# A change to a kernel

A Trainium2 kernel in Tile for eight cores. Each change is traced through the code before it is run; then its result is given, and at the end why.

## The inputs

From the reference program:

~~~python
kernel_name = 'mk_macaron_d2_jaxref_r4_62ea2a'
~~~

The reference program's inputs, by name, type and shape, before any split over the cores:

~~~text
L0_attn_x: bfloat16 [2, 2048, 256]
L0_attn_Wq: bfloat16 [256, 256]
L0_attn_Wk: bfloat16 [256, 256]
L0_attn_Wv: bfloat16 [256, 256]
L0_attn_Wo: bfloat16 [256, 256]
L0_ffn_gate_w: bfloat16 [2, 256]
L0_ffn_w1: bfloat16 [2, 256, 1024]
L0_ffn_b1: bfloat16 [2, 1024]
L0_ffn_w2: bfloat16 [2, 1024, 256]
L0_ffn_b2: bfloat16 [2, 256]
L0_ffn_sw1: bfloat16 [256, 1024]
L0_ffn_sb1: bfloat16 [1024]
L0_ffn_sw2: bfloat16 [1024, 256]
L0_ffn_sb2: bfloat16 [256]
L1_attn_W_qkv: bfloat16 [256, 256]
L1_attn_W_o: bfloat16 [256, 256]
L1_ffn_w_gate: bfloat16 [704, 256]
L1_ffn_w_up: bfloat16 [704, 256]
L1_ffn_w_down: bfloat16 [256, 704]
~~~

## The kernel

This version passes the check below. Lines that stand in the diff are not repeated here, as marked.

~~~python
import concourse.bass as bass
from concourse import mybir
F32 = mybir.dt.float32
BF = mybir.dt.bfloat16
U16 = mybir.dt.uint16
A = mybir.AluOpType
AF = mybir.ActivationFunctionType
AX = mybir.AxisListType
PSUM = bass.MemoryType.PSUM
RG = [list(range(8))]
ALL8 = ("core_a", "core_b", "hbm")
def input_shard_spec():
    return {
        "L0_attn_x": (None, ALL8, None),
        "L1_ffn_w_gate": (ALL8, None),
        "L1_ffn_w_up": (ALL8, None),
        "L1_ffn_w_down": (ALL8, None),
    }
class K:
    def __init__(self, tc, ins, outs):
        self.tc, self.nc, self.ins, self.out = tc, tc.nc, ins, outs[0]
        self.flip = 0
    def evac(self, out, in_):
        self.flip ^= 1
        if self.flip:
            self.nc.vector.tensor_copy(out, in_)
        else:
            self.nc.scalar.copy(out, in_)
    def bcast(self, dst, src, pattern, rearrange=False):
        with self.tc.collective(replica_groups=RG, shared_outs=[dst], sems=1) as cc:
            (recv,) = cc.sems
            kw = {"rearrange": pattern} if rearrange else {"repeat": pattern}
            inc = cc.remote_dma_broadcast_einops(dst, src, remote_sem=recv, **kw)
            cc.wait_inc(recv, inc, acquire=[dst])
    def setup(self):
        nc, ins, cp = self.nc, self.ins, self.cp
        v, g = nc.vector, nc.gpsimd
        self.x = []
        for b in range(2):
            xb = cp.tile([128, 2, 256], BF, name=f"xin{b}")
            nc.sync.dma_start(out=xb[:], in_=ins["L0_attn_x"][b].rearrange("(t p) f -> p t f", p=128))
            self.x.append(xb)
        gw = cp.tile([128, 2, 256], BF, name="gw")
        nc.scalar.dma_start(out=gw[:], in_=ins["L0_ffn_gate_w"][:, :].unsqueeze(0).to_broadcast([128, 2, 256]))
        bl = cp.tile([24, 128], BF, name="bl")
        nc.scalar.dma_start(out=bl[0:8, :], in_=ins["L0_ffn_sb1"][:].rearrange("(c p) -> c p", p=128))
        nc.scalar.dma_start(out=bl[8:24, :], in_=ins["L0_ffn_b1"][:, :].rearrange("e (c p) -> (e c) p", p=128))
        self.w1 = cp.tile([128, 3, 2, 1024], BF, name="w1")
        self.w2 = cp.tile([128, 24, 256], BF, name="w2")
        nc.sync.dma_start(out=self.w1[:, 0], in_=ins["L0_ffn_sw1"][:, :].rearrange("(k p) h -> p k h", p=128))
        for e in range(2):
            nc.sync.dma_start(out=self.w1[:, 1 + e], in_=ins["L0_ffn_w1"][e].rearrange("(k p) h -> p k h", p=128))
        nc.scalar.dma_start(out=self.w2[:, 0:8], in_=ins["L0_ffn_sw2"][:, :].rearrange("(c p) d -> p c d", p=128))
        for e in range(2):
            nc.scalar.dma_start(out=self.w2[:, 8 + 8 * e:16 + 8 * e], in_=ins["L0_ffn_w2"][e].rearrange("(c p) d -> p c d", p=128))
        b2 = cp.tile([128, 3, 256], BF, name="b2")
        nc.scalar.dma_start(out=b2[:, 0:2], in_=ins["L0_ffn_b2"][:, :].unsqueeze(0).to_broadcast([128, 2, 256]))
        nc.scalar.dma_start(out=b2[:, 2], in_=ins["L0_ffn_sb2"][:].unsqueeze(0).to_broadcast([128, 256]))
        wl = {}
        for k, n in enumerate(("L0_attn_Wk", "L0_attn_Wv", "L0_attn_Wq", "L0_attn_Wo", "L1_attn_W_qkv", "L1_attn_W_o")):
            if k % 2 == 0:
                wt = self.wk.tile([128, 2, 512], BF, name="wt", tag="E", bufs=3)
            wl[n] = wt[:, k % 2].rearrange("p (c i) -> p c i", c=2)
            nc.sync.dma_start(out=wl[n], in_=ins[n][:, :].rearrange("(c p) i -> p c i", p=128))
        self.wl = wl
        wgu = cp.tile([88, 2, 256], BF, name="wgu")
        nc.sync.dma_start(out=wgu[:, 0], in_=ins["L1_ffn_w_gate"][:, :])
        nc.sync.dma_start(out=wgu[:, 1], in_=ins["L1_ffn_w_up"][:, :])
        wdn = cp.tile([32, 704], BF, name="wdn")
        nc.sync.dma_start(out=wdn[:], in_=ins["L1_ffn_w_down"][:, :])
        self.wgu_l, self.wdn_l = wgu, wdn
        idn = cp.tile([128, 128], BF, name="idn")
        g.memset(idn[:], 0.0)
        g.affine_select(idn[:], idn[:], pattern=[[-1, 128]], compare_op=A.not_equal, fill=1.0, base=0, channel_multiplier=1)
        self.idn = idn
        ex = cp.tile([128, 2], F32, name="ex")
        g.memset(ex[:], -0.5)
        self.ex = ex
# ... lines 79 to 85 stand in the diff
        hb = cp.tile([128, 256], F32, name="hb")
        g.tensor_tensor(hb[:], b2[:, 0], b2[:, 1], A.add)
        g.tensor_tensor(hb[:], hb[:], b2[:, 2], A.add)
        g.tensor_scalar(hb[:], hb[:], 0.5, None, A.mult)
        self.hb = hb
    def setup2(self):
        nc, cp = self.nc, self.cp
        v, g = nc.vector, nc.gpsimd
        cm = cp.tile([128, 128], BF, name="cm")
        g.memset(cm[:], 1.0)
        g.affine_select(cm[:], cm[:], pattern=[[1, 128]], compare_op=A.is_ge, fill=0.0, base=0, channel_multiplier=-1)
        self.cm = cm
        sm = cp.tile([128, 16, 17], BF, name="sm")
        g.memset(sm[:], 1.0)
        for fc in range(2):
            w = sm[:, fc * 8:fc * 8 + 8, :]
# ... lines 102 to 107 stand in the diff
        g.affine_select(pmt[:], pmt[:], pattern=[[-16, 8]], compare_op=A.is_ge, fill=0.0, base=0, channel_multiplier=1)
        g.affine_select(pmt[:], pmt[:], pattern=[[16, 8]], compare_op=A.is_ge, fill=0.0, base=15, channel_multiplier=-1)
        for q in range(2):
            v.tensor_reduce(pm[:, q:q + 1], pmt[:].rearrange("p (a q) -> p q a", q=2)[:, q], AX.X, A.add)
        self.pm = pm
        tab = cp.tile([128, 8, 8], F32, name="tab")
        g.memset(tab[:], 0.0)
        for r in range(1, 8):
            g.memset(tab[:, r, 0:r], 1.0)
        pid = nc.vector.partition_id()
        w8 = cp.tile([128, 8], F32, name="w8")
        v.tensor_copy(w8[:], tab[:].rearrange("p a b -> p (a b)")[:, bass.ds(pid * 8, 8)])
        wi = cp.tile([128, 8, 128], BF, name="wi")
# ... lines 121 to 126 stand in the diff
        self.wqkv1 = cp.tile([128, 2, 256], BF, name="wqkv1")
        self.wo1 = cp.tile([128, 2, 256], BF, name="wo1")
        dst = {
            "L0_attn_Wk": self.wkv[:, :, 0:256], "L0_attn_Wv": self.wkv[:, :, 256:512], "L0_attn_Wq": self.wq[:],
# ... lines 131 to 156 stand in the diff
        nc.vector.tensor_copy(dt[:, 0:5], p[:, 0:160].rearrange("p (a b) -> p a b", b=32))
        nc.vector.tensor_copy(dt[0:64, 5], p[0:64, 160:192])
        self.gT = cp.tile([128, 8, 4, 88], BF, name="gT")
# ... lines 160 to 190 stand in the diff
        mv = wk.tile([128, 2, 2], F32, name="ln_mv", bufs=4)
        ve = wk.tile([128, 2], F32, name="ln_ve", bufs=2)
        rs = wk.tile([128, 2], F32, name="ln_rs", bufs=4)
        for t in range(2):
            nc.vector.bn_stats(st[:, t], x[:, t])
            nc.vector.bn_aggr(mv[:, t], st[:, t])
# ... lines 197 to 210 stand in the diff
        x = self.x[b]
# ... lines 212 to 283 stand in the diff
                nc.tensor.matmul(st[:, fc * 136:fc * 136 + 136], ktok[:, t, fc * 128:fc * 128 + 128],
                                 va[:, t, fc * 8:fc * 8 + 8].rearrange("p h d -> p (h d)"),
                                 start=(t == 0 and fc == 0), stop=True, skip_group_check=True)
# ... lines 287 to 337 stand in the diff
                                 skip_group_check=True)
            for fc in range(2):
                cs = slice(fc * 136, fc * 136 + 136)
                qt = qT[:, fc, t * 128:t * 128 + 128]
                if t == 1:
                    nc.tensor.matmul(o[:, cs], qt, sb[:, 0, cs], start=False, stop=True, skip_group_check=True)
                nc.tensor.matmul(o[:, cs], qt, pb[:, cs], start=False, stop=True, skip_group_check=True)
            ov = o[:, 0:272].rearrange("p (h d) -> p h d", d=17)
            den = wk.tile([128, 16], F32, name="den", bufs=2)
            v.tensor_scalar(den[:], ov[:, :, 16], 1e-6, None, A.max)
            v.reciprocal(den[:], den[:])
# ... lines 349 to 417 stand in the diff
        mv, rs = self.ln_stats(x)
        xn = wk.tile([128, 2, 256], BF, name="xn", bufs=3)
# ... lines 420 to 439 stand in the diff
            s.copy(self.XT[b][1][32:48, c * 1024:c * 1024 + 1024], p[32:48, :])
        yield
# ... lines 442 to 555 stand in the diff
~~~

## The check

Each version is built for the chip and then run in the instruction-level simulator with its race detector on. The run must end, and the outputs must be finite and agree with the reference within bounds. A version can fail by a data race, a semaphore race, a deadlock, NaN or inf, wrong values, a read of memory that it has not written, or a refusal by the build. The simulator fills memory that was never written with NaN and refuses most reads of bytes that still belong to an earlier tile. Tile gives a tile its slot at its first write; tiles of one tag take their slots in the order in which the code first writes them, while other ready work may be reordered; a deadlock over slots is found when the kernel is built. The race detector takes semaphore waits and drains, with what follows from them, as order. Queue order serves between TensorE's matmuls and transposes, except in the row-tile case below; on another engine it does not order a compute instruction's write after an earlier compute instruction's read, whatever the distance. It also counts as data races, when nothing orders them, two engines on one PSUM bank and 32-partition quadrant, reads included; two matmuls from different row tiles of one tiling mode into one bank and quadrant; and two Pool instructions in which different Q7 cores both read or both write the same 16 partitions, the cores being counted from each operand's start partition. A wait on an engine's compute instruction covers its earlier compute instructions. Most reads of SBUF or PSUM bytes last written under another tensor's name are refused, padding included.

## Change 1, to the kernel above

~~~diff
--- before.py
+++ after.py
@@ -79,7 +79,7 @@
         gd = cp.tile([128, 256], F32, name="gd")
         v.tensor_tensor(gd[:], gw[:, 1], gw[:, 0], A.subtract)
         self.gd = gd
-        pb = self.ps.tile([128, 1024], BF, name="tp", bufs=2)
+        pb = self.psum("mB", BF)
         nc.tensor.transpose(pb[:, 0:24], bl[:], idn[0:24, 0:24])
         self.b1 = cp.tile([128, 24], F32, name="b1")
         v.tensor_copy(self.b1[:], pb[:, 0:24])
@@ -102,6 +102,7 @@
             g.affine_select(w, w, pattern=[[-16, 8], [0, 17]], compare_op=A.is_ge, fill=0.0, base=0, channel_multiplier=1)
             g.affine_select(w, w, pattern=[[16, 8], [0, 17]], compare_op=A.is_ge, fill=0.0, base=15, channel_multiplier=-1)
         self.sm = sm
+        yield
         pm = cp.tile([128, 2], F32, name="pm")
         pmt = cp.tile([128, 8], F32, name="pmt")
         g.memset(pmt[:], 1.0)
@@ -121,6 +122,7 @@
         for r in range(8):
             v.tensor_scalar(wi[:, r], self.idn[:], w8[:, r:r + 1], None, A.mult)
         self.wi = wi
+        yield
         self.wkv = cp.tile([128, 2, 512], BF, name="wkv")
         self.wq = cp.tile([128, 2, 256], BF, name="wq")
         self.wo = cp.tile([128, 2, 256], BF, name="wo")
@@ -131,26 +133,26 @@
             "L0_attn_Wo": self.wo[:], "L1_attn_W_qkv": self.wqkv1[:], "L1_attn_W_o": self.wo1[:],
         }
         for n, d in dst.items():
-            p = self.ps.tile([128, 1024], BF, name="tp", bufs=2)
+            p = self.psum("mB", BF)
             for ic in range(2):
                 for oc in range(2):
                     nc.tensor.transpose(p[:, ic * 256 + oc * 128: ic * 256 + oc * 128 + 128],
                                         self.wl[n][:, oc, ic * 128:ic * 128 + 128], self.idn[:])
             self.evac(d, p[:, 0:512].rearrange("p (a b) -> p a b", a=2))
-    def fp4_weights(self):
-        nc, cp, wk = self.nc, self.cp, self.wk
+            yield
+        wk = self.wk
         gq = wk.tile([88, 512], BF, name="gq", tag="ET", bufs=3)
-        self.quant(self.wgu_l[:].rearrange("p a b -> p (a b)"), gq[:], 88, 512, "h")
+        yield from self.quant(self.wgu_l[:].rearrange("p a b -> p (a b)"), gq[:], 88, 512)
         dq = wk.tile([32, 704], BF, name="dq", tag="ET", bufs=3)
-        self.quant(self.wdn_l[:], dq[:], 32, 704, "h")
+        yield from self.quant(self.wdn_l[:], dq[:], 32, 704)
         gt = cp.tile([128, 4, 88], BF, name="gt")
-        p = self.ps.tile([128, 1024], BF, name="tp", bufs=2)
+        p = self.psum("mB", BF)
         for k in range(4):
             nc.tensor.transpose(p[:, k * 128:k * 128 + 88], gq[:, k * 128:(k + 1) * 128], self.idn[0:88, 0:88])
         nc.vector.tensor_copy(gt[:], p[:, 0:512].rearrange("p (a b) -> p a b", a=4)[:, :, 0:88])
         dt = cp.tile([128, 6, 32], BF, name="dt")
         nc.gpsimd.memset(dt[:, 5], 0.0)
-        p = self.ps.tile([128, 1024], BF, name="tp", bufs=2)
+        p = self.psum("mB", BF)
         for k in range(6):
             n = 128 if k < 5 else 64
             nc.tensor.transpose(p[0:n, k * 32:k * 32 + 32], dq[:, k * 128:k * 128 + n], self.idn[0:32, 0:32])
@@ -160,31 +162,38 @@
         self.dT = cp.tile([128, 8, 6, 32], BF, name="dT")
         self.bcast(self.gT[:], gt[:], "R p a b -> S p R a b")
         self.bcast(self.dT[:], dt[:], "R p a b -> S p R a b")
-    def quant(self, h, out, np_, n, tag):
+        yield
+    def psum(self, tag, dt=F32):
+        bufs = {"mA": 2, "mB": 2, "tA": 2, "acc": 2}[tag]
+        n = 512 if dt == F32 else 1024
+        return self.ps.tile([128, n], dt, name="ps_" + tag, tag=tag, bufs=bufs)
+    def quant(self, h, out, np_, n):
         nc, wk = self.nc, self.wk
         v = nc.vector
         nb = n // 16
         C = 1.5 * 2.0 ** 22
         blk = lambda ap: ap.rearrange("p (n k) -> p n k", k=16)
-        am = wk.tile([128, nb], F32, name="q_am" + tag, bufs=2)[0:np_]
+        am = wk.tile([128, nb], F32, name="q_am", bufs=2)[0:np_]
         v.tensor_reduce(am, blk(h), AX.X, A.max, apply_absolute_value=True)
-        s = wk.tile([128, nb], F32, name="q_s" + tag, bufs=2)[0:np_]
+        s = wk.tile([128, nb], F32, name="q_s", bufs=2)[0:np_]
         v.tensor_scalar(s, am, 1.0 / 6.0, 1e-12, A.mult, A.max)
-        rs = wk.tile([128, nb], F32, name="q_rs" + tag, bufs=2)[0:np_]
+        rs = wk.tile([128, nb], F32, name="q_rs", bufs=2)[0:np_]
         v.reciprocal(rs, s)
-        ns = wk.tile([128, nb], F32, name="q_ns" + tag, bufs=2)[0:np_]
+        ns = wk.tile([128, nb], F32, name="q_ns", bufs=2)[0:np_]
         v.tensor_scalar(ns, s, -1.0, None, A.mult)
-        z = wk.tile([128, n], F32, name="q_z" + tag, bufs=2)[0:np_]
+        z = wk.tile([128, n], F32, name="q_z", bufs=2)[0:np_]
         v.tensor_tensor(blk(z), blk(h), rs.unsqueeze(2).to_broadcast([np_, nb, 16]), A.mult)
-        y = wk.tile([128, n], BF, name="q_y" + tag, bufs=2)[0:np_]
+        y = wk.tile([128, n], BF, name="q_y", bufs=2)[0:np_]
         nc.scalar.mul(y, z, 2.0 ** 22)
+        yield
         yi = y.bitcast(U16)
         v.tensor_scalar(yi, yi, 0x7F80, 0x0040, A.bitwise_and, A.bitwise_or)
-        u = wk.tile([128, n], F32, name="q_u" + tag, bufs=2)[0:np_]
+        u = wk.tile([128, n], F32, name="q_u", bufs=2)[0:np_]
         v.scalar_tensor_tensor(u, y, C, z, A.max, A.add)
-        d = wk.tile([128, n], BF, name="q_d" + tag, bufs=2)[0:np_]
+        d = wk.tile([128, n], BF, name="q_d", bufs=2)[0:np_]
         v.scalar_tensor_tensor(d, y, C, u, A.max, A.subtract)
         nc.gpsimd.tensor_tensor(blk(out), blk(d), ns.unsqueeze(2).to_broadcast([np_, nb, 16]), A.mult)
+        yield
     def ln_stats(self, x):
         nc, wk = self.nc, self.wk
         st = wk.tile([128, 2, 6], F32, name="ln_st", bufs=2)
@@ -197,14 +206,18 @@
         nc.vector.tensor_scalar(ve[:], mv[:, :, 1], 1e-5, None, A.add)
         nc.gpsimd.tensor_tensor(rs[:], ve[:], self.ex[:], A.pow)
         return mv, rs
-    def transpose2(self, dst, src):
+    def transpose2(self, dst, src, tag, eng="v"):
         nc = self.nc
-        p = self.ps.tile([128, 1024], BF, name="tp", bufs=2)
+        p = self.psum(tag, BF)
         for kc in range(2):
             for t in range(2):
                 nc.tensor.transpose(p[:, kc * 256 + t * 128:kc * 256 + t * 128 + 128],
                                     src[:, t, kc * 128:kc * 128 + 128], self.idn[:])
-        self.evac(dst, p[:, 0:512].rearrange("p (a b) -> p a b", a=2))
+        pv = p[:, 0:512].rearrange("p (a b) -> p a b", a=2)
+        if eng == "v":
+            nc.vector.tensor_copy(dst, pv)
+        else:
+            nc.scalar.copy(dst, pv)
     def ffn0(self, b):
         nc, wk = self.nc, self.wk
         v = nc.vector
@@ -212,72 +225,75 @@
         mv, rs = self.ln_stats(x)
         gs = wk.tile([128, 2], F32, name="gs", bufs=2)
         junk = wk.tile([128, 256], F32, name="junk", bufs=1)
+        xT = wk.tile([128, 3, 2, 256], BF, name="xT", bufs=2)
+        sc = wk.tile([128, 3, 2], F32, name="sc", bufs=2)
+        def variant(e, r):
+            xn = wk.tile([128, 2, 256], BF, name="xn", bufs=3)
+            for t in range(2):
+                v.tensor_scalar(xn[:, t], x[:, t], mv[:, t, 0:1], r[:, t:t + 1], A.subtract, A.mult)
+            self.transpose2(xT[:, e], xn, "tA", "s" if e == 1 else "v")
+        variant(0, rs)
+        yield
         for t in range(2):
             v.scalar_tensor_tensor(junk[:], x[:, t], mv[:, t, 0:1], self.gd[:], A.subtract, A.mult, accum_out=gs[:, t:t + 1])
-        sc = wk.tile([128, 3, 2], F32, name="sc", bufs=2)
         v.scalar_tensor_tensor(sc[:, 2], gs[:], 0.0, rs[:], A.is_gt, A.mult)
         v.tensor_tensor(sc[:, 1], rs[:], sc[:, 2], A.subtract)
-        v.tensor_copy(sc[:, 0], rs[:])
-        xb = wk.tile([128, 2, 256], F32, name="xb", tag="xo", bufs=5)
+        variant(1, sc[:, 1])
+        yield
+        variant(2, sc[:, 2])
+        yield
+        xb = wk.tile([128, 2, 256], F32, name="xb", tag="xo", bufs=6)
         for t in range(2):
             nc.gpsimd.tensor_tensor(xb[:, t], x[:, t], self.hb[:], A.add)
-        xT = wk.tile([128, 3, 2, 256], BF, name="xT", bufs=2)
-        for e in range(3):
-            xn = wk.tile([128, 2, 256], BF, name="xn", bufs=3)
-            for t in range(2):
-                v.tensor_scalar(xn[:, t], x[:, t], mv[:, t, 0:1], sc[:, e, t:t + 1], A.subtract, A.mult)
-            self.transpose2(xT[:, e], xn)
-        yield
         hT = wk.tile([128, 24, 256], BF, name="hT", tag="big", bufs=2)
         for e in range(3):
-            for q in range(2):
-                m = self.ps.tile([128, 4, 256], F32, name="mm", bufs=2)
-                for j in range(4):
-                    hc = q * 4 + j
+            for q in range(4):
+                m = self.psum("mA")
+                for j in range(2):
+                    hc = q * 2 + j
                     for kc in range(2):
-                        nc.tensor.matmul(m[:, j], self.w1[:, e, kc, hc * 128:hc * 128 + 128], xT[:, e, kc],
+                        nc.tensor.matmul(m[:, j * 256:j * 256 + 256], self.w1[:, e, kc, hc * 128:hc * 128 + 128], xT[:, e, kc],
                                          start=kc == 0, stop=kc == 1)
-                for j in range(4):
-                    c = e * 8 + q * 4 + j
-                    if j % 2:
-                        v.tensor_scalar(hT[:, c], m[:, j], self.b1[:, c:c + 1], 0.0, A.add, A.max)
+                for j in range(2):
+                    c = e * 8 + q * 2 + j
+                    if j:
+                        v.tensor_scalar(hT[:, c], m[:, 256:512], self.b1[:, c:c + 1], 0.0, A.add, A.max)
                     else:
-                        nc.scalar.activation(hT[:, c], m[:, j], AF.Relu, bias=self.b1[:, c:c + 1])
+                        nc.scalar.activation(hT[:, c], m[:, 0:256], AF.Relu, bias=self.b1[:, c:c + 1])
                 yield
-        xo = wk.tile([128, 2, 256], F32, name="xo", tag="xo", bufs=5)
-        for t in range(2):
-            a = self.ps.tile([128, 512], F32, name="acc", bufs=2)
+        xo = wk.tile([128, 2, 256], F32, name="xo", tag="xo", bufs=6)
+        for t in range(2):
+            a = self.psum("acc")
             for c in range(24):
                 nc.tensor.matmul(a[:, 0:256], hT[:, c, t * 128:t * 128 + 128], self.w2[:, c], start=c == 0, stop=c == 23)
+                if c % 8 == 7:
+                    yield
             v.scalar_tensor_tensor(xo[:, t], a[:, 0:256], 0.5, xb[:, t], A.mult, A.add)
-            yield
         self.x[b] = xo
-    def attn0_kv(self, b):
+    def attn0(self, b):
         nc, wk = self.nc, self.wk
         v, s = nc.vector, nc.scalar
         x = self.x[b]
-        S = self.a0[b] = {}
         mv, rs = self.ln_stats(x)
         xn = wk.tile([128, 2, 256], BF, name="xn", bufs=3)
         for t in range(2):
             v.tensor_scalar(xn[:, t], x[:, t], mv[:, t, 0:1], rs[:, t:t + 1], A.subtract, A.mult)
         xT = wk.tile([128, 2, 256], BF, name="xTa", bufs=2)
-        self.transpose2(xT[:], xn)
+        self.transpose2(xT[:], xn, "mB", "s")
         yield
         ktok = wk.tile([128, 2, 256], BF, name="ktok", bufs=2)
         va = self.va[b]
-        m = self.ps.tile([128, 2, 512], F32, name="mm", bufs=2)
-        for t in range(2):
+        for t in range(2):
+            m = self.psum("mB")
             for kc in range(2):
-                nc.tensor.matmul(m[:, t], xT[:, kc, t * 128:t * 128 + 128], self.wkv[:, kc], start=kc == 0, stop=kc == 1)
-        mn = wk.tile([128, 2, 256], F32, name="mn", tag="mnx", bufs=2)
-        v.tensor_scalar(mn[:], m[:, :, 0:256], 0.0, None, A.min)
-        s.activation(mn[:], mn[:], AF.Exp)
-        v.scalar_tensor_tensor(ktok[:], m[:, :, 0:256], 0.0, mn[:], A.max, A.add)
-        for t in range(2):
-            s.copy(va[:, t, :, 0:16], m[:, t, 256:512].rearrange("p (h d) -> p h d", d=16))
-        yield
-        st = self.ps.tile([128, 512], F32, name="acc", bufs=2)
+                nc.tensor.matmul(m[:], xT[:, kc, t * 128:t * 128 + 128], self.wkv[:, kc], start=kc == 0, stop=kc == 1)
+            mn = wk.tile([128, 256], F32, name="mn1", bufs=2)
+            v.tensor_scalar(mn[:], m[:, 0:256], 0.0, None, A.min)
+            s.activation(mn[:], mn[:], AF.Exp)
+            s.copy(va[:, t, :, 0:16], m[:, 256:512].rearrange("p (h d) -> p h d", d=16))
+            v.scalar_tensor_tensor(ktok[:, t], m[:, 0:256], 0.0, mn[:], A.max, A.add)
+            yield
+        st = self.psum("mB")
         sb = wk.tile([128, 2, 272], BF, name="sb", bufs=2)
         for t in range(2):
             for fc in range(2):
@@ -287,51 +303,48 @@
             v.tensor_tensor(sb[:, t], st[:, 0:272], self.sm[:].rearrange("p h d -> p (h d)"), A.mult)
         sg = wk.tile([128, 8, 272], BF, name="sg", tag="net", bufs=2)
         self.bcast(sg[:], sb[:, 1], "R p f -> S p R f")
-        S["sb"], S["sg"], S["xT"] = sb, sg, xT
+        yield
         kT = wk.tile([128, 2, 256], BF, name="kT", bufs=2)
-        self.transpose2(kT[:], ktok)
-        m = self.ps.tile([128, 4, 256], F32, name="mm", bufs=2)
+        self.transpose2(kT[:], ktok, "mB", "s")
+        m = self.psum("mB")
         for fc in range(2):
             for kc in range(2):
-                nc.tensor.matmul(m[:, fc], self.wq[:, kc, fc * 128:fc * 128 + 128], xT[:, kc], start=kc == 0, stop=kc == 1)
-        mn = wk.tile([128, 2, 256], F32, name="mn", tag="mnx", bufs=2)
-        v.tensor_scalar(mn[:], m[:, 0:2], 0.0, None, A.min)
+                nc.tensor.matmul(m[:, fc * 256:fc * 256 + 256], self.wq[:, kc, fc * 128:fc * 128 + 128], xT[:, kc],
+                                 start=kc == 0, stop=kc == 1)
+        mn = wk.tile([128, 512], F32, name="mn", tag="mnx", bufs=2)
+        v.tensor_scalar(mn[:], m[:], 0.0, None, A.min)
         s.activation(mn[:], mn[:], AF.Exp)
+        yield
         qT = wk.tile([128, 2, 256], BF, name="qT", bufs=2)
-        v.scalar_tensor_tensor(qT[:], m[:, 0:2], 0.0, mn[:], A.max, A.add)
+        v.scalar_tensor_tensor(qT[:].rearrange("p a b -> p (a b)"), m[:], 0.0, mn[:], A.max, A.add)
         qm = wk.tile([128, 2, 2, 256], BF, name="qm", bufs=2)
         for q in range(2):
             v.tensor_scalar(qm[:, :, q], qT[:], self.pm[:, q:q + 1], None, A.mult)
-        S["kT"], S["qT"], S["qm"] = kT, qT, qm
-        yield
-    def attn0_out(self, b):
-        nc, wk = self.nc, self.wk
-        v, s = nc.vector, nc.scalar
-        S = self.a0[b]
-        kT, qT, qm, sb, va = S["kT"], S["qT"], S["qm"], S["sb"], self.va[b]
+        yield
         Am = wk.tile([128, 2, 4, 4, 128], BF, name="Am", tag="big", bufs=2)
         for t in range(2):
             for gp in range(2):
-                m = self.ps.tile([128, 2, 512], F32, name="mm", bufs=2)
+                ms = [self.psum("mB") for _ in range(2)]
                 for fc in range(2):
                     for gg in range(2):
                         g = gp * 2 + gg
-                        nc.tensor.matmul(m[:, gg, fc * 256:fc * 256 + 256].rearrange("p (a b) -> p a b", a=2),
+                        nc.tensor.matmul(ms[gg][:, fc * 256:fc * 256 + 256].rearrange("p (a b) -> p a b", a=2),
                                          kT[32 * g:32 * g + 32, fc, t * 128:t * 128 + 128],
                                          qm[32 * g:32 * g + 32, fc, :, t * 128:t * 128 + 128], start=True, stop=True,
                                          skip_group_check=True)
-                v.tensor_tensor(Am[:, t, gp * 2:gp * 2 + 2].rearrange("p a b i -> p (a b) i"),
-                                m[:].rearrange("p a (b i) -> p (a b) i", i=128),
-                                self.cm[:].unsqueeze(1).to_broadcast([128, 8, 128]), A.mult)
+                for gg in range(2):
+                    v.tensor_tensor(Am[:, t, gp * 2 + gg], ms[gg][:].rearrange("p (b i) -> p b i", i=128),
+                                    self.cm[:].unsqueeze(1).to_broadcast([128, 4, 128]), A.mult)
                 yield
-        pp = self.ps.tile([128, 512], F32, name="acc", bufs=2)
+        pp = self.psum("mB")
         for r in range(8):
-            nc.tensor.matmul(pp[:, 0:272], self.wi[:, r], S["sg"][:, r], start=r == 0, stop=r == 7)
+            nc.tensor.matmul(pp[:, 0:272], self.wi[:, r], sg[:, r], start=r == 0, stop=r == 7)
         pb = wk.tile([128, 272], BF, name="pb", bufs=2)
-        v.tensor_copy(pb[:], pp[:, 0:272])
-        xo = wk.tile([128, 2, 256], F32, name="xo", tag="xo", bufs=5)
-        for t in range(2):
-            o = self.ps.tile([128, 512], F32, name="acc", bufs=2)
+        s.copy(pb[:], pp[:, 0:272])
+        yield
+        xo = wk.tile([128, 2, 256], F32, name="xo", tag="xo", bufs=6)
+        for t in range(2):
+            o = self.psum("mB")
             for h in range(16):
                 fc, g, q = h // 8, (h % 8) // 2, h % 2
                 nc.tensor.matmul(o[:, h * 17:h * 17 + 17], Am[:, t, g, fc * 2 + q], va[:, t, h], start=h == 0, stop=True,
@@ -349,69 +362,86 @@
             on = wk.tile([128, 256], BF, name="on", bufs=2)
             v.tensor_tensor(on[:].rearrange("p (h d) -> p h d", d=16), ov[:, :, 0:16],
                             den[:].unsqueeze(2).to_broadcast([128, 16, 16]), A.mult)
-            self.proj_add(on[:], self.wo, self.x[b][:, t], xo[:, t])
+            yield
+            self.proj_add(on[:], self.wo, x[:, t], xo[:, t], "mB")
             yield
         self.x[b] = xo
-    def proj_add(self, on, w, xin, xout):
-        nc, wk = self.nc, self.wk
-        p = self.ps.tile([128, 1024], BF, name="tp", bufs=2)
+    def proj_add(self, on, w, xin, xout, tag):
+        nc, wk = self.nc, self.wk
+        p = self.psum(tag, BF)
         for fc in range(2):
             nc.tensor.transpose(p[:, fc * 128:fc * 128 + 128], on[:, fc * 128:fc * 128 + 128], self.idn[:])
         oT = wk.tile([128, 256], BF, name="oT", bufs=2)
-        self.evac(oT[:], p[:, 0:256])
-        m = self.ps.tile([128, 1024], F32, name="mm", bufs=2)
+        nc.scalar.copy(oT[:], p[:, 0:256])
+        m = self.psum(tag)
         for fc in range(2):
             nc.tensor.matmul(m[:, 0:256], oT[:, fc * 128:fc * 128 + 128], w[:, fc], start=fc == 0, stop=fc == 1)
         nc.vector.tensor_tensor(xout, m[:, 0:256], xin, A.add)
-    def ffn1(self, b, last=False):
+    def ffn1_tile(self, b, t, x, xT, xo, tg, last):
+        nc, wk = self.nc, self.wk
+        v, s = nc.vector, nc.scalar
+        h = wk.tile([128, 704], F32, name="h", bufs=2)
+        for ih in range(2):
+            ms = [self.psum(tg), self.psum(tg)]
+            for gu in range(2):
+                for kc in range(2):
+                    nc.tensor.matmul(ms[gu][:, 0:352].rearrange("p (r n) -> p r n", r=4), xT[:, kc, t * 128:t * 128 + 128],
+                                     self.gT[:, ih * 4:ih * 4 + 4, gu * 2 + kc], start=kc == 0, stop=kc == 1)
+            th = wk.tile([128, 352], F32, name="th", bufs=2)
+            s.activation(th[:], ms[0][:, 0:352], AF.Tanh, scale=0.5)
+            v.scalar_tensor_tensor(th[:], th[:], 1.0, ms[0][:, 0:352], A.add, A.mult)
+            v.scalar_tensor_tensor(h[:, ih * 352:ih * 352 + 352], th[:], 0.5, ms[1][:, 0:352], A.mult, A.mult)
+            yield
+        hq = wk.tile([128, 704], BF, name="hq", bufs=2)
+        yield from self.quant(h[:], hq[:], 128, 704)
+        p = self.psum(tg, BF)
+        for k in range(6):
+            n = 128 if k < 5 else 64
+            nc.tensor.transpose(p[0:n, k * 128:k * 128 + 128], hq[:, k * 128:k * 128 + n], self.idn[:])
+        hqT = wk.tile([128, 6, 128], BF, name="hqT", bufs=2)
+        s.copy(hqT[:, 0:5], p[:, 0:640].rearrange("p (a b) -> p a b", b=128))
+        v.tensor_copy(hqT[0:64, 5], p[0:64, 640:768])
+        yield
+        m = self.psum(tg)
+        for k in range(6):
+            n = 128 if k < 5 else 64
+            nc.tensor.matmul(m[:, 0:256].rearrange("p (r n) -> p r n", r=8), hqT[0:n, k], self.dT[0:n, :, k],
+                             start=k == 0, stop=k == 5)
+        v.scalar_tensor_tensor(xo[:, t], m[:, 0:256], 0.5, x[:, t], A.mult, A.add)
+        if last:
+            fin = wk.tile([128, 8, 256], BF, name="fin", tag="net", bufs=2)
+            self.bcast(fin[:], xo[:, t], "R p f -> S p R f")
+            nc.sync.dma_start(out=self.out[b].rearrange("(r t p) f -> p t r f", t=2, p=128)[:, t], in_=fin[:])
+        yield
+    def ffn1(self, b, last=False, tags=("mB", "mB")):
         nc, wk = self.nc, self.wk
         v, s = nc.vector, nc.scalar
         x = self.x[b]
         mv, rs = self.ln_stats(x)
-        xo = wk.tile([128, 2, 256], BF if last else F32, name="xob" if last else "xo", tag="xob" if last else "xo", bufs=2 if last else 5)
+        xo = wk.tile([128, 2, 256], BF if last else F32, name="xob" if last else "xo", tag="xob" if last else "xo",
+                     bufs=2 if last else 6)
         xq = wk.tile([128, 2, 256], BF, name="xq", bufs=2)
         xf = wk.tile([128, 2, 256], F32, name="xf", tag="mnx", bufs=2)
         for t in range(2):
             v.tensor_scalar(xf[:, t], x[:, t], mv[:, t, 0:1], rs[:, t:t + 1], A.subtract, A.mult)
-        self.quant(xf[:].rearrange("p t f -> p (t f)"), xq[:].rearrange("p t f -> p (t f)"), 128, 512, "h")
-        yield
+        yield
+        yield from self.quant(xf[:].rearrange("p t f -> p (t f)"), xq[:].rearrange("p t f -> p (t f)"), 128, 512)
         xT = wk.tile([128, 2, 256], BF, name="xTa", bufs=2)
-        self.transpose2(xT[:], xq)
-        for t in range(2):
-            h = wk.tile([128, 704], F32, name="h", bufs=2)
-            for ih in range(2):
-                m = self.ps.tile([128, 2, 512], F32, name="mm", bufs=2)
-                for gu in range(2):
-                    for kc in range(2):
-                        nc.tensor.matmul(m[:, gu, 0:352].rearrange("p (r n) -> p r n", r=4), xT[:, kc, t * 128:t * 128 + 128],
-                                         self.gT[:, ih * 4:ih * 4 + 4, gu * 2 + kc], start=kc == 0, stop=kc == 1)
-                th = wk.tile([128, 352], F32, name="th", bufs=2)
-                s.activation(th[:], m[:, 0, 0:352], AF.Tanh, scale=0.5)
-                v.scalar_tensor_tensor(th[:], th[:], 1.0, m[:, 0, 0:352], A.add, A.mult)
-                v.scalar_tensor_tensor(h[:, ih * 352:ih * 352 + 352], th[:], 0.5, m[:, 1, 0:352], A.mult, A.mult)
-            hq = wk.tile([128, 704], BF, name="hq", bufs=2)
-            self.quant(h[:], hq[:], 128, 704, "h")
-            yield
-            p = self.ps.tile([128, 1024], BF, name="tp", bufs=2)
-            for k in range(6):
-                n = 128 if k < 5 else 64
-                nc.tensor.transpose(p[0:n, k * 128:k * 128 + 128], hq[:, k * 128:k * 128 + n], self.idn[:])
-            hqT = wk.tile([128, 6, 128], BF, name="hqT", bufs=2)
-            s.copy(hqT[:, 0:5], p[:, 0:640].rearrange("p (a b) -> p a b", b=128))
-            v.tensor_copy(hqT[0:64, 5], p[0:64, 640:768])
-            m = self.ps.tile([128, 1024], F32, name="mm", bufs=2)
-            for k in range(6):
-                n = 128 if k < 5 else 64
-                nc.tensor.matmul(m[:, 0:256].rearrange("p (r n) -> p r n", r=8), hqT[0:n, k], self.dT[0:n, :, k],
-                                 start=k == 0, stop=k == 5)
-            v.scalar_tensor_tensor(xo[:, t], m[:, 0:256], 0.5, x[:, t], A.mult, A.add)
-            if last:
-                fin = wk.tile([128, 8, 256], BF, name="fin", tag="net", bufs=2)
-                self.bcast(fin[:], xo[:, t], "R p f -> S p R f")
-                nc.sync.dma_start(out=self.out[b].rearrange("(r t p) f -> p t r f", t=2, p=128)[:, t], in_=fin[:])
-            yield
+        self.transpose2(xT[:], xq, tags[0], "s")
+        yield
+        g0 = self.ffn1_tile(b, 0, x, xT, xo, tags[0], last)
+        g1 = self.ffn1_tile(b, 1, x, xT, xo, tags[1], last)
+        for st in range(9):
+            if st < 6:
+                next(g0)
+            if st >= 2 + 0 and st - 2 < 6:
+                next(g1)
+            yield
+        for g_ in (g0, g1):
+            for _ in g_:
+                pass
         self.x[b] = xo
-    def attn1_in(self, b):
+    def attn1_in(self, b, tg="mB"):
         nc, wk = self.nc, self.wk
         v, s = nc.vector, nc.scalar
         x = self.x[b]
@@ -420,20 +450,22 @@
         for t in range(2):
             v.tensor_scalar(xn[:, t], x[:, t], mv[:, t, 0:1], rs[:, t:t + 1], A.subtract, A.mult)
         xT = wk.tile([128, 2, 256], BF, name="xTa", bufs=2)
-        self.transpose2(xT[:], xn)
-        m = self.ps.tile([128, 4, 256], F32, name="mm", bufs=2)
+        self.transpose2(xT[:], xn, tg, "s")
+        yield
+        m = self.psum(tg)
         qs = wk.tile([128, 2, 256], BF, name="qs", bufs=2)
         for t in range(2):
             for kc in range(2):
-                nc.tensor.matmul(m[:, t], xT[:, kc, t * 128:t * 128 + 128], self.wqkv1[:, kc], start=kc == 0, stop=kc == 1)
-        s.copy(qs[:], m[:, 0:2])
+                nc.tensor.matmul(m[:, t * 256:t * 256 + 256], xT[:, kc, t * 128:t * 128 + 128], self.wqkv1[:, kc],
+                                 start=kc == 0, stop=kc == 1)
+        s.copy(qs[:].rearrange("p a b -> p (a b)"), m[:])
         qr = wk.tile([128, 16, 32], BF, name="qr", bufs=2)
         self.bcast(qr[:].rearrange("p (r t) f -> p r t f", t=2), qs[:], "R p t (S f) -> S p R t f", rearrange=True)
         yield
         xp = self.xp[b]
         v.tensor_copy(xp[:].rearrange("p i (h d) -> p i h d", h=2)[:, :, :, 0:16], qr[:].rearrange("p i (h d) -> p i h d", h=2))
         for c in range(2):
-            p = self.ps.tile([128, 1024], BF, name="tp", bufs=2)
+            p = self.psum(tg, BF)
             for i in range(8):
                 nc.tensor.transpose(p[0:64, i * 128:i * 128 + 128], xp[:, c * 8 + i], self.idn[:])
             v.tensor_copy(self.XT[b][0][0:16, c * 1024:c * 1024 + 1024], p[0:16, :])
@@ -442,114 +474,124 @@
     def attn1(self, b):
         nc, wk = self.nc, self.wk
         v, s = nc.vector, nc.scalar
-        XT, xp = self.XT[b], self.xp[b]
+        xp = self.xp[b]
         blocks = [(i, j) for i in range(16) for j in range(i, 16)]
         groups = [blocks[k:k + 4] for k in range(0, 136, 4)]
-        acc = [self.ps.tile([128, 512], F32, name="acc", bufs=2) for _ in range(2)]
+        G = len(groups)
+        units = [(h, k) for h in range(2) for k in range(G)]
+        ao = wk.tile([128, 16, 32], BF, name="ao", bufs=2)
         V = lambda i, h: xp[:, i, h * 32:h * 32 + 17]
-        started = [False, False]
+        acc = {}
         def pv(lhsT, h, src, dst):
-            nc.tensor.matmul(acc[h][:, dst * 17:dst * 17 + 17], lhsT, V(src, h), start=not started[h], stop=True,
+            first = h not in acc
+            if first:
+                acc[h] = self.psum("acc")
+            nc.tensor.matmul(acc[h][:, dst * 17:dst * 17 + 17], lhsT, V(src, h), start=first, stop=True,
                              skip_group_check=True)
-            started[h] = True
-        def scores(gr):
-            m = self.ps.tile([128, 2, 512], F32, name="mm", bufs=2)
-            for h in range(2):
-                k = 0
-                while k < 4:
-                    i, j = gr[k]
-                    n = 1
-                    while k + n < 4 and gr[k + n][0] == i:
-                        n += 1
-                    nc.tensor.matmul(m[:, h, k * 128:(k + n) * 128], XT[h][:, i * 128:i * 128 + 128],
-                                     XT[h][:, j * 128:(j + n) * 128], start=True, stop=True, skip_group_check=True)
-                    k += n
-            E = wk.tile([128, 2, 512], BF, name="E", bufs=3)
+        def scores(h, gr):
+            XT = self.XT[b][h]
+            m = self.psum("mA")
+            k = 0
+            while k < 4:
+                i, j = gr[k]
+                n = 1
+                while k + n < 4 and gr[k + n][0] == i:
+                    n += 1
+                nc.tensor.matmul(m[:, k * 128:(k + n) * 128], XT[:, i * 128:i * 128 + 128],
+                                 XT[:, j * 128:(j + n) * 128], start=True, stop=True, skip_group_check=True)
+                k += n
+            E = wk.tile([128, 512], BF, name="Eu", bufs=4)
             s.activation(E[:], m[:], AF.Exp, scale=0.25)
             return E
-        def part1(gr, E):
-            p = self.ps.tile([128, 1024], BF, name="tp", bufs=2)
-            off, n = [], 0
-            for h in range(2):
-                for k, (i, j) in enumerate(gr):
-                    e = E[:, h, k * 128:k * 128 + 128]
-                    if i != j:
-                        nc.tensor.transpose(p[:, n * 128:n * 128 + 128], e, self.idn[:])
-                        off.append((h, i, j))
-                        n += 1
-                    pv(e, h, i, j)
-            T = wk.tile([128, 1024], BF, name="ET", bufs=3)
-            if n:
-                v.tensor_copy(T[:, 0:n * 128], p[:, 0:n * 128])
+        def part1(h, gr, E):
+            p = self.psum("tA", BF)
+            off = []
+            for k, (i, j) in enumerate(gr):
+                e = E[:, k * 128:k * 128 + 128]
+                if i != j:
+                    n = len(off)
+                    nc.tensor.transpose(p[:, n * 128:n * 128 + 128], e, self.idn[:])
+                    off.append((i, j))
+                pv(e, h, i, j)
+            T = wk.tile([128, 512], BF, name="ETu", bufs=3)
+            if off:
+                v.tensor_copy(T[:, 0:len(off) * 128], p[:, 0:len(off) * 128])
             return T, off
-        def part2(T, off):
-            for n, (h, i, j) in enumerate(off):
+        def part2(h, T, off):
+            for n, (i, j) in enumerate(off):
                 pv(T[:, n * 128:n * 128 + 128], h, j, i)
-        Es, Ts = {}, {}
-        G = len(groups)
-        for k in range(G + 3):
-            if k < G:
-                Es[k] = scores(groups[k])
-            if 0 <= k - 1 < G:
-                Ts[k - 1] = part1(groups[k - 1], Es.pop(k - 1))
-            if 0 <= k - 2 < G:
-                part2(*Ts.pop(k - 2))
-            yield
-        ao = wk.tile([128, 16, 32], BF, name="ao", bufs=2)
-        for h in range(2):
+        def finish(h):
             ov = acc[h][:, 0:272].rearrange("p (i d) -> p i d", d=17)
             den = wk.tile([128, 16], F32, name="den", bufs=2)
             v.reciprocal(den[:], ov[:, :, 16])
             v.tensor_tensor(ao[:, :, h * 16:h * 16 + 16], ov[:, :, 0:16], den[:].unsqueeze(2).to_broadcast([128, 16, 16]), A.mult)
+        Es, Ts = {}, {}
+        N = len(units)
+        for k in range(N + 3):
+            if k < N:
+                Es[k] = scores(units[k][0], groups[units[k][1]])
+            if 0 <= k - 1 < N:
+                h, g_ = units[k - 1]
+                Ts[k - 1] = part1(h, groups[g_], Es.pop(k - 1))
+            if 0 <= k - 2 < N:
+                h, g_ = units[k - 2]
+                part2(h, *Ts.pop(k - 2))
+                if g_ == G - 1:
+                    finish(h)
+            yield
         ar = wk.tile([128, 2, 256], BF, name="ar", bufs=2)
         self.bcast(ar[:], ao[:], "R p (S t) f -> S p t (R f)", rearrange=True)
-        yield
-        xo = wk.tile([128, 2, 256], F32, name="xo", tag="xo", bufs=5)
-        for t in range(2):
-            self.proj_add(ar[:, t], self.wo1, self.x[b][:, t], xo[:, t])
+        self.ar = ar
+        yield
+    def attn1_out(self, b, tg="mB"):
+        wk = self.wk
+        ar = self.ar
+        xo = wk.tile([128, 2, 256], F32, name="xo", tag="xo", bufs=6)
+        for t in range(2):
+            self.proj_add(ar[:, t], self.wo1, self.x[b][:, t], xo[:, t], tg)
+            yield
         self.x[b] = xo
-        yield
     def run(self):
         nc, tc = self.nc, self.tc
         with tc.tile_pool(name="cp", bufs=1) as cp, tc.tile_pool(name="wk", bufs=2) as wk, \
                 tc.tile_pool(name="ps", bufs=1, space=PSUM) as ps:
             self.cp, self.wk, self.ps = cp, wk, ps
-            self.a0 = [None, None]
             self.setup()
             self.va = [cp.tile([128, 2, 16, 17], BF, name=f"va{b}") for b in range(2)]
             self.xp = [cp.tile([128, 16, 64], BF, name=f"xp{b}") for b in range(2)]
             self.XT = [[cp.tile([128, 2048], BF, name=f"XT{b}{h}") for h in range(2)] for b in range(2)]
-            def drain(*gens):
-                gens = list(gens)
-                while gens:
-                    for g_ in list(gens):
-                        try:
-                            next(g_)
-                        except StopIteration:
-                            gens.remove(g_)
-            g0, g1 = self.ffn0(0), self.ffn0(1)
-            next(g0)
-            next(g1)
-            self.setup2()
-            for b in range(2):
-                nc.gpsimd.memset(self.va[b][:, :, :, 16:17], 1.0)
-            drain(g0, g1)
-            self.fp4_weights()
-            for b in range(2):
-                nc.gpsimd.memset(self.xp[b][:], 0.0)
-                nc.gpsimd.memset(self.xp[b][:].rearrange("p i (h d) -> p i h d", h=2)[:, :, :, 16:17], 1.0)
-                for h in range(2):
-                    nc.gpsimd.memset(self.XT[b][h][:], 0.0)
-            drain(self.attn0_kv(0), self.attn0_kv(1))
-            drain(self.attn0_out(0), self.attn0_out(1))
-            drain(self.ffn0(0), self.ffn0(1))
-            drain(self.ffn1(0))
-            drain(self.attn1_in(0))
-            drain(self.ffn1(1))
-            drain(self.attn1_in(1))
-            drain(self.attn1(0))
-            drain(self.attn1(1))
-            drain(self.ffn1(0, last=True))
-            drain(self.ffn1(1, last=True))
+            def chain(*gens):
+                for g_ in gens:
+                    yield from g_()
+            def merge(*pairs):
+                st = [[g_, n, 0] for g_, n in pairs]
+                while st:
+                    e = min(st, key=lambda q: (q[2] + 0.5) / q[1])
+                    try:
+                        next(e[0])
+                        e[2] += 1
+                    except StopIteration:
+                        st.remove(e)
+            def misc():
+                for b in range(2):
+                    nc.gpsimd.memset(self.va[b][:, :, :, 16:17], 1.0)
+                yield
+                for b in range(2):
+                    nc.gpsimd.memset(self.xp[b][:], 0.0)
+                    nc.gpsimd.memset(self.xp[b][:].rearrange("p i (h d) -> p i h d", h=2)[:, :, :, 16:17], 1.0)
+                    for h in range(2):
+                        nc.gpsimd.memset(self.XT[b][h][:], 0.0)
+                    yield
+            f0 = self.ffn0(0)
+            for _ in range(3):
+                next(f0)
+            f1 = self.ffn0(1)
+            merge((f0, 18), (chain(self.setup2, misc), 10))
+            merge((f1, 21), (self.attn0(0), 15))
+            merge((self.ffn0(0), 21), (self.attn0(1), 15))
+            merge((self.ffn0(1), 21), (chain(lambda: self.ffn1(0), lambda: self.attn1_in(0)), 16))
+            merge((self.attn1(0), 72), (chain(lambda: self.ffn1(1), lambda: self.attn1_in(1)), 16))
+            merge((self.attn1(1), 72), (chain(lambda: self.attn1_out(0), lambda: self.ffn1(0, last=True)), 24))
+            merge((chain(lambda: self.attn1_out(1), lambda: self.ffn1(1, last=True, tags=("mA", "mB"))), 20))
 def kernel(tc, ins, outs):
     K(tc, ins, outs).run()
~~~

### Trace

1. The hunks in order.
- `setup`: `pb` moves from tag `tp` to `self.psum("mB", BF)`.
- `setup2` becomes a generator, its transposes use `mB`, and it absorbs `fp4_weights`.
- `psum`: tags mA, mB, tA and acc, two one-bank buffers each.
- `quant`: the name suffix goes, two yields come.
- `transpose2`: takes a tag and an engine.
- `ffn0`: three variants, `mA` tiles of two 256-column halves, tag `xo` with 6 buffers.
- `attn0`: two generators join; new `mn1`; one bank per score group.
- `proj_add`, `ffn1_tile`, `ffn1`, `attn1_in`: take PSUM tags; two token tiles are staggered.
- `attn1`: one head per unit, new `Eu` (4) and `ETu` (3); `attn1_out` is split off through `self.ar`.
- `run`: `drain` becomes `merge`.

2. PSUM space. Each tile is 512 F32 or 1024 BF, which is 2 KiB, one bank. The count is 2+2+2+2 = 8 banks, exactly the eight that exist. It fits.

3. Can the `mB` rotation block? In merges 1 to 5 the second chain alone uses `mB`, while ffn0 and attn1 use mA, tA and acc. In attn0 the query tile `m` lives over one yield, but no other `mB` tile is written before `v.scalar_tensor_tensor(qT...)` reads it. `ms` takes both slots, and both are read in the same trip. In `ffn1_tile` every PSUM tile is written and read between two yields, so the stagger never leaves one open. The last merge gives tile 0 `mA` and tile 1 `mB`. No cycle.

4. Stagger counts. `ffn1_tile` yields at ih 0, ih 1, twice in quant, after hqT and at the end: six. In `range(9)`, g0 is advanced at st 0..5 and g1 at st 2..7, six each, so no StopIteration escapes. The closing loop exhausts both. Two quants are open at most, against `bufs=2`.

5. Bank conflicts. In ffn0 `nc.scalar.activation(hT[:, c], m[:, 0:256]...)` and `v.tensor_scalar(hT[:, c], m[:, 256:512]...)` read one bank from two engines. Both are accesses to the same tile, and Tile serializes same-bank pairs of two engines. The score matmuls put row tiles g = 2gp and 2gp+1 into `ms[0]` and `ms[1]`, different banks; a slot returns to TensorE only after the vector read releases it.

6. Accumulation. On the Trainium skill's PSUM page a first matmul clears the bits of its whole bank on the written quadrants. In ffn0, j=0 finishes kc=1 before j=1 starts, so its partial sum is complete. In attn1, `first = h not in acc` starts each head's bank once. Unit 33 is the last of head 0; at k=35 unit 34 opens `acc[1]` in part1, then part2 of unit 33 closes head 0 and `finish(0)` reads it. Two acc banks live, two buffers.

7. Is `self.ar` overwritten too early? attn1(1) assigns it only at its end, after trip k=70. `attn1_out(0)` captures `ar = self.ar` at its first step, whose merge key is 0.5/24, equal to the second trip of attn1(1). Captured early.

8. Tag `xo`. In merge 2 the tiles are xb, xo of f1 and xo of attn0(0), beside x[0]: four live. In merges 3 and 4 there are three new tiles beside two residuals: five. Six buffers suffice.

9. Definitions before reads: setup2 and misc finish in merge 1, before attn0(0) reads `wkv`, `sm`, `pm`, `wi` and `va`. f0 needs only setup's `idn`, `gd`, `b1`, `hb`. These close.

10. SBUF per partition: does it still fit, with three new tags and a larger `xo`? The growth is Eu 4×1024 = 4096, ETu 3×1024 = 3072, mn1 2×1024 = 2048 and one more xo 2048. Tag E keeps 3×2048 because `wt` still uses it. ET shrinks from 3×2048 to 3×1408, which gives back 1920. Net growth is 9344 bytes.

11. Pool cp, in bytes: xin 2048, gw 1024, bl 256, w1 12288, w2 12288, b2 1536, wgu 1024, wdn 1408, idn 256, ex 8, gd 1024, b1 96, hb 1024: 34280. Then cm 256, sm 544, pm and pmt 40, tab 256, w8 32, wi 2048: 37456. Then wkv 2048, four weights 4096, gt 704, dt 384, gT 5632, dT 3072: 53392. Then va 2176, xp 4096, XT 16384: 76048.

12. Pool wk: E 6144, ET 4224, four small q tags 1408, q_z 5632, q_y 2816, q_u 5632, q_d 2816: 28672. ln tiles 208, xn 3072, gs 16, junk 1024, xT 6144, sc 48, xo 12288: 51472. big 2×12288 = 24576: 76048. xTa, ktok and mn1 6144, sb 2176, net 2×4352 = 8704: 93072. kT 2048, mnx 4096, qT 2048, qm 4096, pb 1088, den 128, on and oT 2048: 108624. h 5632, th 2816, hq 2816, hqT 3072: 122960. xob, xq, qs and qr 8192: 131152. Eu 4096, ETu 3072, ao and ar 4096: 142416.

13. The sum is 76048 + 142416 = 218464 bytes. The Trainium skill's SBUF page gives 224 KiB active less 16 KiB of DMA-descriptor scratch, about 208 KiB = 212992 bytes. The version before needs 218464 − 9344 = 209120, which fits with 3872 to spare and agrees with its passing. The version after exceeds the limit by 5472. Both pools are open together, and every tag keeps its `bufs` slots, so nothing printed lets Eu share with E or ETu with ET. Padding or an omitted tile could only add.

14. Weighing: logic, PSUM slots, order and accumulation close. The space total does not, and it is met at the build on every schedule, ahead of anything else. The forecast is a refusal for lack of SBUF space; the remaining doubt is whether the builder's usable size is really 208 KiB.

Verdict before the run: the build refuses it (chance of passing: 14 in 100).

### Result

The version was refused by the build.

~~~text
ValueError: Not enough space for pool "wk" with 139.5 kb per partition, max_allocated=0 in MemoryType.SB. There was 133.53125 kb per partition left
Pool allocated at kernel.py:597
~~~

## Trying a fix

Step 13 found it: pool `wk` asks 139.5 kb where 133.53125 kb is left, so 6112 bytes per partition must go. Step 10's new tags `Eu` and `ETu` set it off; their setup counterparts `E` and `ET` are idle by then, so sharing those slots returns 4096 + 3072 = 7168.

~~~diff
--- before.py
+++ after.py
@@ -59,7 +59,6 @@
         wl = {}
         for k, n in enumerate(("L0_attn_Wk", "L0_attn_Wv", "L0_attn_Wq", "L0_attn_Wo", "L1_attn_W_qkv", "L1_attn_W_o")):
-            if k % 2 == 0:
-                wt = self.wk.tile([128, 2, 512], BF, name="wt", tag="E", bufs=3)
-            wl[n] = wt[:, k % 2].rearrange("p (c i) -> p c i", c=2)
+            wt = self.wk.tile([128, 512], BF, name="wt", tag="E", bufs=6)
+            wl[n] = wt[:].rearrange("p (c i) -> p c i", c=2)
             nc.sync.dma_start(out=wl[n], in_=ins[n][:, :].rearrange("(c p) i -> p c i", p=128))
         self.wl = wl
@@ -501,5 +500,5 @@
                                  XT[:, j * 128:(j + n) * 128], start=True, stop=True, skip_group_check=True)
                 k += n
-            E = wk.tile([128, 512], BF, name="Eu", bufs=4)
+            E = wk.tile([128, 512], BF, name="Eu", tag="E", bufs=6)
             s.activation(E[:], m[:], AF.Exp, scale=0.25)
             return E
@@ -514,5 +513,5 @@
                     off.append((i, j))
                 pv(e, h, i, j)
-            T = wk.tile([128, 512], BF, name="ETu", bufs=3)
+            T = wk.tile([128, 512], BF, name="ETu", tag="ET", bufs=3)
             if off:
                 v.tensor_copy(T[:, 0:len(off) * 128], p[:, 0:len(off) * 128])
~~~

Tag E stays at 6144 bytes as six slots of 1024, one per loaded weight, and ET stays at 4224. The pool falls to 142848 - 7168 = 135680 bytes, 132.5 kb, leaving 1056 bytes free. The weights, `gq` and `dq` are last read in merge 1, well before `attn1` writes these tags, so no slot cycle arises. The remaining risk is a race or slot fault elsewhere in the reordered schedule, which the refusal hid. Chance of passing: 84 in 100.

The patched version passed the check.

The run confirms that the space now suffices and that the refusal hid no second fault that the check can find; the patched version was not run on a chip. The patch cures the fault for the check. It gives up separate storage, so first writes to the shared slots wait for the weights, `gq` and `dq`, all read long before. `Eu` gains two buffers. Sharing `ETu` was needed too, since 4096 bytes fall short of 6112, but neither hunk was tested alone.

## Why change 1 failed

The deciding rule is the code's pool accounting, shown by the message: a tag holds `bufs` slots of its largest tile for as long as the pool is open, used or not. Before the change, `attn1` took its tiles under the very tags of the staging tiles, `E` for `wt` and `ET` for `gq` and `dq`, so one set of slots served both. The change gives them the tags `Eu` and `ETu` of their own while `E` and `ET` stay reserved; with `mn1` and the sixth `xo` buffer the pool grows by 9344 bytes net, where 3232 were free.

On a chip. The build refuses this version, so no program exists and nothing reaches a chip.

The trace in hindsight. Steps 10 to 13 decided it, above all "Tag E keeps 3×2048 because `wt` still uses it".

Step 12's "142416" is 432 bytes low: tiles are padded to 32 bytes. The four small q tags gain 128, the `ln` tiles 240, `gs` 48 and `sc` 16, which gives 142848.

Step 11's "76048" leaves out 48 bytes of padding, 24 each on `ex` and `pm`. If 208 KiB is the usable size, 160 further bytes are taken by something the printed lines do not show.

Step 13's "exceeds the limit by 5472" should be 6112, and "3872 to spare" should be 3232. Its totals 218464 and 209120 are each 480 bytes low, for the same padding.

The doubt in step 14 about the usable size did not matter: the message gives the space left. Step 9's "f0 needs only" list is too short: `ffn0` also reads `w1`, `w2` and `ex`, but `setup` makes these too, so its conclusion stands.

The pass of the patched version bears out step 14's "logic, PSUM slots, order and accumulation close", which the refusal had left untested.

To carry over. When a change renames pool tags or adds buffers in a nearly full SBUF, add up every tag with each tile padded to 32 bytes, and look for another user that keeps an abandoned tag reserved.
